# A change to a kernel

A Trainium2 kernel in raw Bass. Each change is traced through the code before it is run; then its result is given, and at the end why.

## The inputs

The reference program's inputs, by name, type and shape:

~~~text
x: float32 [1, 2048, 256]
ctx_1024: float32 [1, 1601, 256]
L0_attn_Wq: float32 [256, 256]
L0_attn_Wk: float32 [256, 256]
L0_attn_Wv: float32 [256, 256]
L0_attn_Wo: float32 [256, 256]
L0_xattn_Wq: float32 [256, 1024]
L0_xattn_bq: float32 [1024]
L0_xattn_Wk: float32 [256, 1024]
L0_xattn_bk: float32 [1024]
L0_xattn_Wv: float32 [256, 1024]
L0_xattn_bv: float32 [1024]
L0_xattn_Wo: float32 [1024, 256]
L0_xattn_bo: float32 [256]
L0_xattn_ln_gamma: float32 [256]
L0_xattn_ln_beta: float32 [256]
L0_ffn_kernel: bfloat16 [256, 256]
L0_ffn_input_scale: float32 [1]
L0_ffn_kernel_scale: float32 [1]
L0_ffn_bias: bfloat16 [256]
~~~

## The kernel

This version passes the check below. Parts that the changes do not touch are left out, as marked.

~~~python
from collections import namedtuple
from contextlib import ExitStack
import numpy as np
import concourse.bass as bass
from concourse import mybir
F32, F32R = mybir.dt.float32, mybir.dt.float32r
BF16, F16, I32 = mybir.dt.bfloat16, mybir.dt.float16, mybir.dt.int32
ALU, ACT, AX = mybir.AluOpType, mybir.ActivationFunctionType, mybir.AxisListType
P = 128
T, D, S = 2048, 256, 1601
NT = T // P
DC = D // P
H = 16
DH1, DH2 = D // H, 64
NS, NFULL = -(-S // P), S // P
SE = S + S % 2
# ... lines 17 to 30 stand in the diff
MINUS_POS, POS, ONES, ZEROS = 2 * H, 2 * H + 2, 2 * H + 4, 2 * H + 6
STACKED = 4 * DH1
NSTACK = 3
# ... lines 34 to 42 stand in the diff
LAST = S - LAST_AT
CROSS_CHUNKS = [[(0, QUARTER, QUARTER), (QUARTER, 2 * QUARTER, QUARTER)],
                [(2 * QUARTER, 2 * QUARTER + LAST + LAST % 2, LAST), (LAST_AT, LAST_AT + LAST + LAST % 2, LAST)]]
def slopes():
    return np.asarray([2.0 ** (-8.0 * h / H) for h in range(1, H + 1)], np.float32) * np.float32(4)
def alibi_rows():
    pos = np.arange(T, dtype=np.float32)
    whole = slopes()
# ... lines 51 to 63 left out
class Order:
# ... lines 65 to 68 left out
    def put(self, kind, *at, wide=0):
        self.stages.append(Stage(kind, at, self.uses))
        self.uses += wide
# ... lines 72 to 79 left out
    def sweep1(self, cross, h, at_once=False):
# ... lines 81 to 105 left out
    def sweep2(self, cross, h):
        def product():
            b, j, s = self.pending.pop(0)
            self.put("values", cross, h, b, j, s)
            if j == (NS if cross else TB * b + TB) - 1:
                self.put("finish", cross, h, b)
                if cross and h % GH == GH - 1:
                    self.after(3, lambda: self.group_out(h // GH, b))
                elif not cross and h == H - 1:
                    self.put("self_load", b)
                    self.after(3, lambda: self.self_out(b))
        def step(b, j):
            self.put("scores", cross, h, b, j, self.step)
            self.pending.append((b, j, self.step))
            self.step += 1
            if len(self.pending) > LAG:
                product()
            self.pass_step()
        def drain():
            while self.pending:
                product()
        steps = []
        for b in range(NB):
            for j in range(NS if cross else TB * b + TB):
                work = TB if cross else min(TB, TB * b + TB - j) + 1
                steps.append((work, lambda b=b, j=j: step(b, j), b))
        steps.append((1, drain, NB - 1))
        return steps
# ... lines 134 to 146 left out
    def tail(self, b):
        self.put("tail_load", b)
        wide = {"turn": 1, "product": 1}
        for n, kind in enumerate(("statistics", "add_norm", "to_fp8", "rounded", "turn", "product", "store")):
# ... lines 151 to 153 left out
    def project_pair(self, p, queries=True, keys=True):
# ... lines 155 to 157 left out
        if queries:
            steps += [(7, lambda b=b: self.put("project_queries", p, b, wide=1)) for b in range(2)]
            steps.append((0, lambda: self.put("pair_end", p)))
        return steps
    def head_operands(self, h):
# ... lines 163 to 170 stand in the diff
        for work, step, _ in main:
            while at < len(side) and start + (end - start) * side_done / side_whole <= done / whole:
                side_done += side[at][0]
                at += 1
                side[at - 1][1]()
            step()
            done += work
        for _, step in side[at:]:
            step()
# ... lines 180 to 190 left out
    def build(self):
        put = self.put
# ... lines 193 to 207 left out
        first = self.sweep1(False, 0, at_once=True)
# ... lines 209 to 213 left out
        for h in range(H):
# ... lines 215 to 220 left out
            elif h < H - 1:
                context = []
                if h == H - 2:
                    context = [(2, lambda b=b: put("context_turn", b, wide=1)) for b in range(-(-S // BQ))]
                    context += self.project_pair(0, queries=False)
# ... lines 226 to 234 stand in the diff
        for b in range(NB):
            put("resid_turn", b, wide=1)
        put("cross_fill", 1)
        put("resid_bias")
# ... lines 239 to 245 stand in the diff
                put("tail_weights_load")
            if h == H - 1:
                put("tail_weights")
            if h + 1 < H:
# ... lines 250 to 263 left out
class Room:
# ... lines 265 to 267 left out
        self.first = nc.sbuf_base - size
        self.at = 0
    def take(self, shape, dt):
        buf = self.nc.alloc_sbuf_tensor_at(f"{self.name}_{self.count}", [P, *shape], dt,
                                           offset=self.first + self.at)
        self.count += 1
        self.at += -(-int(np.prod(shape)) * mybir.dt.size(dt) // 32) * 32
        assert self.at <= self.size
        return buf[(slice(None),) * (len(shape) + 1)]
    def empty(self):
        self.at = 0
# ... lines 279 to 281 left out
        self.engine, self.past = engine, {}
    def wait_ge(self, sem, count):
        if self.past.get(id(sem), 0) < count:
            self.past[id(sem)] = count
            self.engine.wait_ge(sem, count)
class Steps:
    def __init__(self, sem):
        self.sem, self.count = sem, 0
    def on(self, ins):
        self.count += 1
        ins.then_inc(self.sem, 1)
        return self.count
# ... lines 294 to 296 left out
def _decoder(nc, ctx, A, out):
    def sb(name, shape, dt, stack=ctx):
        return stack.enter_context(nc.sbuf_tensor(name, shape, dt))
    def sem(name):
        return ctx.enter_context(nc.semaphore(name))
    order = Order()
    stages = order.stages
    use_of = {(s.kind, *s.at): s.use for s in stages}
# ... lines 305 to 310 left out
    negate_no, rows_no = {a: n for n, a in enumerate(negates)}, {a: n for n, a in enumerate(rows_at)}
    scores_at = [s.at for s in stages if s.kind == "scores"]
    values_at = [s.at for s in stages if s.kind == "values"]
    finish_no = {s.at: n for n, s in enumerate(s for s in stages if s.kind == "finish")}
# ... lines 315 to 322 stand in the diff
    x_in = [sem(f"x_in{i}") for i in range(2)]
    w_self_in, alibi_in, small_in = sem("w_self_in"), sem("alibi_in"), sem("small_in")
# ... lines 325 to 327 left out
    stack_in = [sem(f"stack_in{i}") for i in range(NSTACK)]
    shift_in = [[sem(f"shift_in{i}_{b}") for b in range(NB)] for i in range(NSTACK)]
    middle_out = [sem(f"middle_out{i}") for i in range(2)]
    stored = [sem(f"stored{i}") for i in range(2)]
# ... lines 332 to 350 stand in the diff
    y_scaled, y_biased, y_added = sem("y_scaled"), sem("y_biased"), sem("y_added")
    inverse_made, w8_scaled, w8_made = sem("inverse_made"), sem("w8_scaled"), sem("w8_made")
    dve_step, pool_step = sem("dve_step"), sem("pool_step")
    def full(use):
        return wide_full[use % 2], use // 2 + 1
    def free(use):
        return wide_free[use % 2], use // 2 + 1
# ... lines 358 to 363 left out
    meanvar = sb("meanvar", [P, NT, 2], F32)
    rstd = sb("rstd", [P, NT], F32)
    minus_half = sb("minus_half", [P, NT], F32)
    maxima = sb("maxima", [P, 2, NT, 2], F32)
# ... lines 368 to 378 stand in the diff
    o_t = sb("o_t", [P, DC, BQ], F32)
    wide = [ctx.enter_context(nc.psum_tensor(f"wide{i}", [P, 2 * BQ], F32)) for i in range(2)]
    scores = [ctx.enter_context(nc.psum_tensor(f"scores{i}", [P, BQ], F32)) for i in range(2)]
    sums = ctx.enter_context(nc.psum_tensor("sums", [P, 2, BQ], F32))
    parts_room = Room(nc, sb, "parts_room", 4 * DC * T * 4)
    stack_rooms = [Room(nc, sb, f"stack_room{i}", 2 * T * 4) for i in range(NSTACK)]
    s1 = ExitStack()
    wo1 = sb("wo1", [P, DC, D], F32, s1)
    part = {(n, p): parts_room.take([DC, T], F32R) for n in "qk" for p in ("hi", "lo")}
    projection_room = stack_rooms[-1]
    x_norm = [projection_room.take([TB, D], F32) for i in range(2)]
# ... lines 390 to 397 stand in the diff
    room = parts_room.empty()
    wq2, wk2 = ([room.take([DC, P], F32) for _ in range(2)] for _ in range(2))
    q_pair, k_pair = room.take([T], F32), room.take([SE], F32)
# ... lines 401 to 416 stand in the diff
    gamma, beta = norm_room.take([D], F32), norm_room.take([D], F32)
    bias8 = norm_room.take([D], BF16)
    w8_raw, w8 = norm_room.take([DC, D], BF16), norm_room.take([DC, D], BF16)
    x_bf, xq, y_bf = ([norm_room.take([HT, D], BF16) for _ in range(2)] for _ in range(3))
# ... lines 421 to 427 left out
    def tiles(b):
        return slice(TB * b, TB * b + TB)
# ... lines 430 to 433 left out
    def stacks_landed(h):
        return stack_in[h % NSTACK], 16 * (3 + 11 * (h // NSTACK + 1))
# ... lines 436 to 448 left out
    def tensor_program(engine):
        pe = Waiting(engine)
        def take(use):
            if use >= 2:
                pe.wait_ge(*free(use - 2))
            return wide[use % 2]
        def transposes(use, src, rows=BQ):
# ... lines 456 to 479 left out
        for kind, at, use in stages:
# ... lines 481 to 503 left out
            elif kind == "chunk":
# ... lines 505 to 518 left out
                for n, (b0, b1, real) in enumerate(todo[ch]):
                    masked = not cross and ch == len(todo) - 1 and n == len(todo[ch]) - 1
                    for j, (q, k) in enumerate(operands):
                        last = engine.matmul(slot[:, n * BQ:n * BQ + b1 - b0], q[:, i * P:(i + 1) * P],
                                             k[:, b0:b1], start=j == 0,
                                             stop=j == len(operands) - 1 and not masked)
                    if masked:
                        last = engine.matmul(slot[:, n * BQ + real - P:n * BQ + real], ident_bf[:, :],
                                             mask_rows[:, :], start=False, stop=True)
                last.then_inc(wide_full[use % 2], 1)
            elif kind == "rows":
                cross, h, b = at
                slot = take(use)
                pe.wait_ge(shift_ready, negate_no[at] + 1)
                engine.transpose(slot[0:TB, 0:P], shift[:, h % 2, tiles(b)],
                                 ident[:, :]).then_inc(wide_full[use % 2], 1)
            elif kind == "scores":
                cross, h, b, j, s = at
# ... lines 537 to 543 stand in the diff
                                  start=True, stop=False)
                    engine.matmul(slot[:kw, :], k_high[h % 2][:, j * P:j * P + kw], q_low[h % 2][:, block(b)],
                                  start=False, stop=True).then_inc(scored, 1)
                else:
                    q0 = max(b * BQ, j * P)
                    n = (b + 1) * BQ - q0
                    last = engine.matmul(slot[:, 0:n], k_stack[h % NSTACK][:, j * P:(j + 1) * P],
                                         q_stack[h % NSTACK][:, q0:q0 + n], start=True, stop=j < TB * b)
                    if j >= TB * b:
                        last = engine.matmul(slot[:, 0:P], ident_bf[:, :], mask_cols[:, :], start=False,
                                             stop=True)
                    last.then_inc(scored, 1)
# ... lines 556 to 588 stand in the diff
                transposes(use, o_self[:, tiles(at[0]), :])
            elif kind == "self_project":
                pe.wait_ge(*free(use_of["self_turn", at[0]]))
# ... lines 592 to 607 left out
            elif kind == "value_tiles":
                pair, t0 = at
                g, c0, wd = pair * HP // GH, (pair * HP % GH) * DH2, HP * DH2
                slot = take(use)
# ... lines 612 to 643 left out
            elif kind == "tail_product":
                b, i = at
                slot = take(use)
                pe.wait_ge(*free(use_of["tail_turn", b, i]))
                pe.wait_ge(w8_made, 1)
                for n in range(HT):
                    for kc in range(DC):
                        last = engine.matmul(slot[:, n * D:(n + 1) * D], xq_t[i][:, kc, n * P:(n + 1) * P],
                                             w8[:, kc, :], start=kc == 0, stop=kc == DC - 1)
                last.then_inc(wide_full[use % 2], 1)
    def scalar_program(engine):
        act = Waiting(engine)
        def turned(use, dst, rows=BQ):
            act.wait_ge(*full(use))
            engine.copy(dst, wide[use % 2][:, :].rearrange("p (c t) -> p c t", c=DC)[:, :, 0:rows]) \
                .then_inc(wide_free[use % 2], 1)
        for kind, at, use in stages:
            if kind == "turn":
                turned(use, norm_t[:, :, block(at[0])])
            elif kind == "queries_keys":
                b, = at
                for n, name in enumerate("qk"):
                    act.wait_ge(*full(use + n))
                    engine.copy(part[name, "hi"][:, :, block(b)],
                                wide[(use + n) % 2][:, :].rearrange("p (c t) -> p c t", c=DC)) \
# ... lines 669 to 681 stand in the diff
                act.wait_ge(*full(use))
                if n >= 2:
                    act.wait_ge(*shift_landed(*rows_at[n - 2]))
                engine.copy(shift_hi[:, b % 2, :], wide[use % 2][0:TB, 0:P]).then_inc(row_hi_made, 1)
            elif kind == "scores":
                cross, h, b, j, s = at
# ... lines 688 to 715 stand in the diff
                turned(use, o_t[:, :, :])
            elif kind == "context_turn":
# ... lines 718 to 720 left out
            elif kind in ("project_keys", "project_queries"):
                p, b = at
                dst, bias, n = (k_pair, bk2, S) if kind == "project_keys" else (q_pair, bq2, T)
                k0, k1 = 2 * b * BQ, min(n, 2 * (b + 1) * BQ)
                act.wait_ge(*full(use))
# ... lines 726 to 730 left out
                engine.activation(dst[:, k0:k1], wide[use % 2][:, 0:k1 - k0], ACT.Identity,
                                  bias=bias[:, p:p + 1]).then_inc(wide_free[use % 2], 1)
            elif kind == "resid_turn":
                turned(use, norm_t[:, :, block(at[0])])
            elif kind == "split_queries":
# ... lines 736 to 738 left out
                act.wait_ge(*free(use_of["project_queries", h // HP, 1]))
                if h >= 2:
                    act.wait_ge(scored, last_step(True, h - 2, NB - 1) + 1)
                engine.copy(q_dup[i][0:DH2, c], q_pair[r:r + DH2, c]).then_inc(q_hi_made, 1)
            elif kind == "split_keys":
                h, = at
                i, r = h % 2, (h % HP) * DH2
                act.wait_ge(cross_filled, i + 1)
                engine.copy(k_high[i][0:DH2, 0:S], k_pair[r:r + DH2, 0:S]).then_inc(k_hi_made, 1)
# ... lines 748 to 764 stand in the diff
                    act.wait_ge(*full(use_of["cross_project", g, b - 1]))
                elif g:
                    act.wait_ge(*full(use_of["cross_project", g - 1, NB - 1]))
                else:
                    act.wait_ge(*full(use_of["self_project", NB - 1]))
                turned(use, o_t[:, :, :])
            elif kind == "tail_weights":
                act.wait_ge(inverse_made, 1)
                act.wait_ge(q_lo_made, 2 * H)
                act.wait_ge(q_hi_made, 2 * H)
                engine.activation(quant_y[0], w8_raw.rearrange("p c n -> p (c n)"), ACT.Copy,
                                  scale=inv_scales[:, 1:2]).then_inc(w8_scaled, 1)
            elif kind == "tail_to_fp8":
# ... lines 778 to 782 left out
                engine.activation(quant_y[i], x_bf[i].rearrange("p t d -> p (t d)"), ACT.Copy,
                                  scale=inv_scales[:, 0:1]).then_inc(x_scaled, 1)
# ... lines 785 to 801 left out
    def vector_program(engine):
        dve = Waiting(engine)
        chain = Steps(dve_step)
        def after_last():
            dve.wait_ge(dve_step, chain.count)
# ... lines 807 to 836 left out
        for kind, at, use in stages:
            if kind == "norm":
# ... lines 839 to 841 left out
                if b >= X_NORM:
                    dve.wait_ge(*full(use_of["turn", b - X_NORM]))
                normalise(stats_of["norm", b], x_norm[b % X_NORM], x_blocks[b % 2], b)
            elif kind == "queries_keys":
                b, = at
                for n, name in enumerate("qk"):
                    dve.wait_ge(parts_hi, 2 * b + n + 1)
                    engine.tensor_tensor(part[name, "lo"][:, :, block(b)],
# ... lines 850 to 867 stand in the diff
                real = {real for _, _, real in segments}
                if len(real) == 1:
                    src = slot[:, :].rearrange("p (n k) -> p n k", k=BQ)[:, 0:len(segments), 0:real.pop()]
                    axes = AX.XY
                else:
                    src, axes = slot[:, 0:BQ + segments[1][2]], AX.X
                dve.wait_ge(consts_set, ALL_CONSTS)
                dve.wait_ge(*full(use))
                engine.tensor_reduce(maxima[:, h % 2, i, ch:ch + 1], src, axes, ALU.max) \
                    .then_inc(wide_free[use % 2], 1)
                newest_max = free(use)
            elif kind == "negate":
                cross, h, b = at
                dve.wait_ge(*newest_max)
# ... lines 882 to 894 stand in the diff
                dve.wait_ge(row_hi_made, n + 1)
                if n >= 2:
                    dve.wait_ge(*shift_landed(*rows_at[n - 2]))
# ... lines 898 to 928 stand in the diff
                dve.wait_ge(*full(use))
                dve.wait_ge(x_in[b % 2], 16 * (2 + b // 2 + 1))
                engine.tensor_tensor(rows[:, :, :], wide[use % 2][:, :].rearrange("p (t d) -> p t d", t=TB),
                                     rows[:, :, :], ALU.add).then_inc(wide_free[use % 2], 1)
            elif kind == "self_norm":
                b, = at
                dve.wait_ge(*free(use_of["self_project", b]))
                statistics(TB * b, TB, lambda t: x_blocks[b % 2][:, t, :])
                dve.wait_ge(scored, last_step(False, H - 3, NB - 1) + 1)
# ... lines 938 to 951 left out
            elif kind == "split_keys":
                h, = at
                i, r = h % 2, (h % HP) * DH2
                dve.wait_ge(*free(use_of["project_keys", h // HP, 1]))
                dve.wait_ge(cross_filled, i + 1)
# ... lines 957 to 961 left out
            elif kind == "value_tiles":
                pair, t0 = at
                g, c0, wd = pair * HP // GH, (pair * HP % GH) * DH2, HP * DH2
# ... lines 965 to 1008 stand in the diff
                dve.wait_ge(*full(use))
                dve.wait_ge(resid_biased, b + 1)
                if g:
                    dve.wait_ge(*free(use_of["cross_project", g - 1, b]))
                engine.tensor_tensor(rb, wide[use % 2][:, :].rearrange("p (t d) -> p t d", t=TB), rb, ALU.add) \
                    .then_inc(wide_free[use % 2], 1)
# ... lines 1015 to 1081 left out
    def pool_program(engine):
        pool = Waiting(engine)
        chain = Steps(pool_step)
        def after_last():
            pool.wait_ge(pool_step, chain.count)
# ... lines 1087 to 1095 left out
        engine.affine_select(out=mask_rows[:, :], in_=mask_rows[:, :], compare_op=ALU.is_ge, fill=MASKED, base=0,
                             pattern=[[-1, P]], channel_multiplier=1).then_inc(consts_set, 1)
        engine.affine_select(out=mask_cols[:, :], in_=mask_cols[:, :], compare_op=ALU.is_ge, fill=MASKED, base=0,
                             pattern=[[1, P]], channel_multiplier=-1).then_inc(consts_set, 1)
        pool.wait_ge(consts_set, ALL_CONSTS)
        for kind, at, use in stages:
            if kind in stats_kinds:
# ... lines 1103 to 1110 left out
                first, n = (TB * at[0], TB) if kind in ("norm", "self_norm") else (TB * at[0] + HT * at[1], HT)
# ... lines 1112 to 1116 left out
            elif kind == "fill":
                i, = at
                if i == NSTACK - 1:
                    for n in range(NB):
                        pool.wait_ge(*full(use_of["self_values", n]))
                engine.drain()
                chain.on(engine.memset(q_stack[i][STACKED:P, :].bitcast(F32), 0.0))
                after_last()
# ... lines 1125 to 1166 stand in the diff
                    pool.wait_ge(values_done, last_step(False, H - 1, NB - 1) + 1)
# ... lines 1168 to 1174 stand in the diff
                chain.on(engine.memset(k_both[i][:, S:SE].bitcast(F32), 0.0))
                after_last()
                chain.on(engine.memset(k_high[i][0:DH2, S:SE].bitcast(F32), 0.0))
# ... lines 1178 to 1180 left out
                engine.memset(k_high[i][DH2:DH2 + 2, :].bitcast(F32), 1.0).then_inc(cross_filled, 1)
                pool.wait_ge(cross_filled, i + 1)
            elif kind == "resid_bias":
                pool.wait_ge(bo2_in, 16)
                for b in range(NB):
                    rb = resid[:, tiles(b), :]
                    pool.wait_ge(*full(use_of["resid_turn", b]))
                    engine.tensor_tensor(rb, rb, bo2[:, :].unsqueeze(1).broadcast_to([P, TB, D]), ALU.add) \
                        .then_inc(resid_biased, 1)
            elif kind == "clear_rows":
                h, = at
                i = h % 2
                if h >= 2:
                    pool.wait_ge(scored, last_step(True, h - 2, NB - 1) + 1)
# ... lines 1195 to 1205 stand in the diff
                engine.tensor_tensor(y_bf[i], y_bf[i], bias8.unsqueeze(1).broadcast_to([P, HT, D]), ALU.add) \
                    .then_inc(y_biased, 1)
            elif kind == "tail_store" and at[0] < NB - 1:
# ... lines 1209 to 1211 left out
                engine.tensor_tensor(xr, xr, y_bf[i], ALU.add).then_inc(y_added, 1)
    def sync_program(engine):
        sp = Waiting(engine)
# ... lines 1215 to 1223 left out
        for kind, at, use in stages:
# ... lines 1225 to 1294 left out
            elif kind == "cross_start":
                sp.wait_ge(values_done, last_step(False, H - 1, NB - 1) + 1)
                sp.wait_ge(*full(use_of["self_project", NB - 1]))
                engine.dma_start(bo2[:, :], A["bo2"].partition_broadcast(P)).then_inc(bo2_in, 16)
            elif kind == "pair_end":
                p, = at
                if p + 2 < NP:
                    sp.wait_ge(*full(use_of["project_queries", p, 1]))
                    sp.wait_ge(*full(use_of["project_keys", p, 1]))
                    load_pair(p + 2)
            elif kind == "cross_project":
                g, b = at
# ... lines 1307 to 1313 stand in the diff
                    sp.wait_ge(*full(use_of["project_queries", p, 1]))
                for dst, name in ((gamma, "gamma"), (beta, "beta"), (bias8, "bias8"), (scales[:, 0:1], "s_in"),
                                  (scales[:, 1:2], "s_w")):
                    engine.dma_start(dst, A[name].partition_broadcast(P)).then_inc(tails_in, 16)
                engine.dma_start(w8_raw, by_chunk(A["w8"])).then_inc(tails_in, 16)
            elif kind == "tail_load":
                b, = at
                for i in range(2):
                    sp.wait_ge(middle_out[i], 32)
# ... lines 1323 to 1350 left out
def kernel(x, ctx_1024, L0_attn_Wq, L0_attn_Wk, L0_attn_Wv, L0_attn_Wo, L0_xattn_Wq, L0_xattn_bq,
# ... lines 1352 to 1369 left out
    ins = {n[:-5]: nc.dram_tensor(n, a.shape, mybir.dt.from_np(a.dtype), kind="ExternalInput").ap()
# ... lines 1371 to 1374 left out
~~~

## The check

Each version is built for the chip and then run in the instruction-level simulator with its race detector on. The run must end, and the outputs must be finite and agree with the reference within bounds. A version can fail by a data race, a semaphore race, a deadlock, NaN or inf, wrong values, a read of memory that it has not written, or a refusal by the build. The simulator fills memory that was never written with NaN and refuses most reads of bytes that still belong to an earlier tile.

## Change 1, to the kernel above

~~~diff
--- before.py
+++ after.py
@@ -17,14 +17,11 @@
 BQ = 512
 NB, TB = T // BQ, BQ // P
 LN_EPS = 1e-5
-POOL_EVERY = 2
 OPERANDS_LAG = 8
 ROWS_LAG = 3
 TAIL_AT, TAIL_APART = (1, 4, 7, 10, 13, 15, 17), 3
 LAG = 4
 MASKED = -1.0e30
-V_BITS = 13
-WEIGHT_BITS = 12
 FP8_MAX = 448.0
 FP8_MIN_NORMAL = 2.0 ** -6
 ROUND_TO_3_BITS = 1.5 * 2.0 ** 20
@@ -34,9 +31,8 @@
 HP = 2
 GH = D // DH2
 NG, NP = H // GH, H // HP
+LAST_VALUES = (NS - 1) // (2 * TB) * 2 * TB
 HT = TB // 2
-VW1, ONE1 = 3 * DH1 + 2, 2 * DH1
-VW2, ONE2 = 2 * DH2 + 2, DH2
 SELF_SCALE, CROSS_SCALE = 1.0 / DH1 ** 0.5, 1.0 / DH2 ** 0.5
 QUARTER = (SE // 4) // 2 * 2
 LAST_AT = (S - (S - 2 * QUARTER - (S - 2 * QUARTER) // 2)) // 2 * 2
@@ -163,8 +159,7 @@
         return [(0, lambda: self.put("clear_rows", h)), (2, lambda: self.put("split_queries", h, 0)),
                 (2, lambda: self.put("split_queries", h, 1)), (2, lambda: self.put("split_keys", h))]
     def head_values(self, pair):
-        return [(6, lambda t0=t0: self.put("value_tiles", pair, t0, wide=1)) for t0 in range(0, NS, 2 * TB)] \
-            + [(4, lambda: self.put("split_values", pair))]
+        return [(6, lambda t0=t0: self.put("value_tiles", pair, t0, wide=1)) for t0 in range(0, NS, 2 * TB)]
     def interleave(self, main, side, start=0.04, end=1.0):
         whole, side_whole = sum(m[0] for m in main), sum(w for w, _ in side) or 1
         at, done, side_done = 0, 0, 0
@@ -226,9 +221,7 @@
                 self.interleave(self.sweep2(False, h), self.mingled(self.sweep1(False, h + 1), context),
                                 start=0.0, end=0.92)
             else:
-                put("clear_pair")
-                *value_tiles, values_split = self.head_values(0)
-                self.interleave(self.sweep2(False, h), value_tiles)
+                self.interleave(self.sweep2(False, h), self.head_values(0))
         while self.soon:
             self.pass_step()
         put("cross_start")
@@ -239,7 +232,6 @@
         first = self.sweep1(True, 0, at_once=True)
         for _, s in self.project_pair(0, keys=False) + self.head_operands(0) + first[0]:
             s()
-        first[1].insert(0, values_split)
         for h in range(H):
             side = []
             if h == H - HP:
@@ -315,8 +307,6 @@
     step_of = {a[:4]: a[4] for a in scores_at}
     def keys_in(at):
         return min(P, S - at[3] * P) if at[0] else P
-    on_pool = [a[4] % POOL_EVERY == 0 and keys_in(a) == P for a in scores_at]
-    lo_before = np.cumsum([0] + on_pool).tolist()
     def last_step(cross, h, b):
         return step_of[cross, h, b, (NS if cross else TB * b + TB) - 1]
     consts_set = sem("consts_set")
@@ -332,19 +322,15 @@
     wide_full = [sem(f"wide_full{i}") for i in range(2)]
     wide_free = [sem(f"wide_free{i}") for i in range(2)]
     scored, values_done = sem("scored"), sem("values_done")
-    exp_hi, exp_full = sem("exp_hi"), sem("exp_full")
-    lo_dve, lo_pool = sem("lo_dve"), sem("lo_pool")
+    exp_done = sem("exp_done")
     shift_ready, row_hi_made = sem("shift_ready"), sem("row_hi_made")
-    sums_copied, recip_ready, block_done = sem("sums_copied"), sem("recip_ready"), sem("block_done")
+    block_done = sem("block_done")
     stats_ready, rstd_ready, normed = sem("stats_ready"), sem("rstd_ready"), sem("normed")
     parts_hi, parts_lo = sem("parts_hi"), sem("parts_lo")
-    v_first, v_second, v_split = sem("v_first"), sem("v_second"), sem("v_split")
     zero_filled = sem("zero_filled")
     added_self = sem("added_self")
     rows_cleared, q_hi_made, q_lo_made = sem("rows_cleared"), sem("q_hi_made"), sem("q_lo_made")
     k_hi_made, k_lo_made, k_own_made = sem("k_hi_made"), sem("k_lo_made"), sem("k_own_made")
-    pair_cleared, v_added, v_top_made, v_top_all = sem("pair_cleared"), sem("v_added"), sem("v_top_made"), sem("v_top_all")
-    v_scale_made, v_hi_made, v_lo_made = sem("v_scale_made"), sem("v_hi_made"), sem("v_lo_made")
     cross_filled, resid_biased, resid_added = sem("cross_filled"), sem("resid_biased"), sem("resid_added")
     beta_added, x_bf_made, x_scaled = sem("beta_added"), sem("x_bf_made"), sem("x_scaled")
     x_rounded, row_scale_made = sem("x_rounded"), sem("row_scale_made")
@@ -368,11 +354,8 @@
     shift = sb("shift", [P, 2, NT], F32)
     shift_hi = sb("shift_hi", [TB, 2, P], F32R)
     shift_lo = sb("shift_lo", [TB, 2, P], F32R)
-    w_full = [sb(f"w_full{i}", [P, BQ], F32) for i in range(4)]
-    w_hi = [sb(f"w_hi{i}", [P, BQ], F16) for i in range(LAG + 2)]
-    w_lo = [sb(f"w_lo{i}", [P, BQ], F16) for i in range(LAG + 2)]
-    NW, NF = len(w_hi), len(w_full)
-    o_sb = [sb(f"o_sb{i}", [P, TB, 2 * DH2 + 1], F32) for i in range(2)]
+    weights = [sb(f"weights{i}", [P, BQ], F32) for i in range(LAG + 4)]
+    NW = len(weights)
     recip = sb("recip", [P, 2, TB], F32)
     norm_room = Room(nc, sb, "norm_room", DC * T * 4)
     norm_t = norm_room.take([DC, T], F32)
@@ -390,8 +373,7 @@
     wq1, wk1, wv1 = (projection_room.take([DC, D], F32) for _ in range(3))
     projection_room.empty()
     q_stack, k_stack = zip(*[(room.take([T], F32R), room.take([T], F32R)) for room in stack_rooms])
-    v_self = sb("v_self", [P, NT, H, VW1], BF16, s1)
-    v_rest = o_t[:, :, :].rearrange("p c t -> p (c t)").rearrange("p (t d) -> p t d", t=TB)
+    v_self = sb("v_self", [P, NT, H, DH1 + 1], F32, s1)
     alibi = sb("alibi", [2 * H + 8, T], F32, s1)
     o_self = norm_t[:, :, :].rearrange("p c t -> p (c t)").rearrange("p (t d) -> p t d", t=NT)
     s1.close()
@@ -401,16 +383,13 @@
     wv2, wo2 = ([room.take([DC, D], F32) for _ in range(2)] for _ in range(2))
     bv2 = [room.take([D], F32) for _ in range(2)]
     bq2, bk2 = room.take([NP], F32), room.take([NP], F32)
-    v_pair = room.take([NS, HP * DH2], F32)
-    v_top, v_power = room.take([2], F32), room.take([2], F32)
-    v_scale, v_unscale = room.take([2], F32), room.take([2], F32)
     ctx_t = room.take([DC, SE], F32)
     o_cross = room.take([NT, D], F32)
     resid_room, *operand_rooms = [stack_rooms[h % NSTACK].empty() for h in range(H - NSTACK, H)]
     resid = resid_room.take([NT, D], F32)
     q_dup, q_low = zip(*[(r.take([T], F32R), r.take([T], F32R)) for r in operand_rooms])
     k_both, k_high, v_cross = zip(*[(sb(f"k_both{i}", [P, SE], F32R), sb(f"k_high{i}", [P, SE], F32R),
-                                     sb(f"v_cross{i}", [P, NS, HP, VW2], F16)) for i in range(2)])
+                                     sb(f"v_cross{i}", [P, NS, HP, DH2 + 1], F32)) for i in range(2)])
     bo2 = sb("bo2", [P, D], F32)
     middle = nc.dram_tensor("x_middle", (T, D), F32, kind="Internal").ap()
     norm_room.empty()
@@ -537,7 +516,7 @@
                 slot = scores[s % 2]
                 pe.wait_ge(*shift_landed(cross, h, b))
                 if s >= 2:
-                    pe.wait_ge(exp_full, s - 1)
+                    pe.wait_ge(exp_done, s - 1)
                 if cross:
                     kw = keys_in(at)
                     engine.matmul(slot[:kw, :], k_both[h % 2][:, j * P:j * P + kw], q_dup[h % 2][:, block(b)],
@@ -556,33 +535,24 @@
             elif kind == "values":
                 cross, h, b, j, s = at
                 kw, i = keys_in(at), s % NW
-                per_bank = 2 if cross else TB
+                n = finish_no[cross, h, b]
                 if cross:
-                    value = v_cross[h // HP % 2][:, j, h % HP, :]
-                    wide_n, narrow_n, last_j = 2 * DH2 + 1, DH2 + 1, NS - 1
-                    pe.wait_ge(v_lo_made, 2 * (h // HP + 1))
+                    value, width, last_j = v_cross[h // HP % 2][:, j, h % HP, :], DH2 + 1, NS - 1
+                    pe.wait_ge(*free(use_of["value_tiles", h // HP, LAST_VALUES]))
                     todo = [(t, t * P) for t in range(TB)]
                 else:
-                    value = v_self[:, j, h, :]
-                    wide_n, narrow_n, last_j = 3 * DH1 + 1, 2 * DH1 + 1, TB * b + TB - 1
-                    pe.wait_ge(v_split, NB)
+                    value, width, last_j = v_self[:, j, h, :], DH1 + 1, TB * b + TB - 1
+                    pe.wait_ge(*free(use_of["self_values", NB - 1]))
                     pe.wait_ge(consts_set, ALL_CONSTS + 1)
                     q0 = max(b * BQ, j * P)
                     todo = [(t, (TB * b + t) * P - q0) for t in range(TB) if TB * b + t >= j]
-                pe.wait_ge(exp_hi, s + 1)
-                if j == 0:
-                    pe.wait_ge(sums_copied, finish_no[cross, h, b])
+                pe.wait_ge(exp_done, s + 1)
+                if j == 0 and n >= 2:
+                    pe.wait_ge(block_done, n - 1)
                 for t, col in todo:
-                    o = sums[:, t // per_bank, (t % per_bank) * (BQ // per_bank):]
-                    engine.matmul(o[:, 0:wide_n], w_hi[i][:kw, col:col + P], value[:kw, 0:wide_n],
-                                  start=j == 0 and t % per_bank == 0, stop=False, skip_group_check=True)
-                    if (t, col) == todo[0]:
-                        if on_pool[s]:
-                            pe.wait_ge(lo_pool, lo_before[s + 1])
-                        else:
-                            pe.wait_ge(lo_dve, s + 1 - lo_before[s + 1])
-                    last = engine.matmul(o[:, 0:narrow_n], w_lo[i][:kw, col:col + P], value[:kw, 0:narrow_n],
-                                         start=False, stop=j == last_j, skip_group_check=True)
+                    last = engine.matmul(sums[:, n % 2, t * P:t * P + width], weights[i][:kw, col:col + P],
+                                         value[:kw, :], start=j == 0 and t == 0, stop=j == last_j,
+                                         skip_group_check=True)
                 last.then_inc(values_done, 1)
             elif kind == "self_turn":
                 pe.wait_ge(block_done, finish_no[False, H - 1, at[0]] + 1)
@@ -669,13 +639,10 @@
                         .then_inc(parts_hi, 1)
             elif kind == "self_values":
                 b, = at
-                vt = v_self[:, tiles(b), :, :]
                 act.wait_ge(*full(use))
-                engine.copy(vt[:, :, :, 0:DH1],
-                            wide[use % 2][:, :].rearrange("p (t h d) -> p t h d", t=TB, h=H)).then_inc(v_first, 1)
-                act.wait_ge(*free(use))
-                engine.copy(vt[:, :, :, DH1:2 * DH1],
-                            v_rest[:, :, :].rearrange("p t (h d) -> p t h d", h=H)).then_inc(v_second, 1)
+                engine.copy(v_self[:, tiles(b), :, 0:DH1],
+                            wide[use % 2][:, :].rearrange("p (t h d) -> p t h d", t=TB, h=H)) \
+                    .then_inc(wide_free[use % 2], 1)
             elif kind == "rows":
                 cross, h, b = at
                 n = rows_no[at]
@@ -688,28 +655,11 @@
                 kw = keys_in(at)
                 n = BQ if cross else (b + 1) * BQ - max(b * BQ, j * P)
                 scale = CROSS_SCALE if cross else SELF_SCALE
-                slot, i, f = scores[s % 2], s % NW, s % NF
                 act.wait_ge(scored, s + 1)
                 if s >= NW:
                     act.wait_ge(values_done, s - NW + 1)
-                engine.activation(w_hi[i][:kw, 0:n], slot[:kw, 0:n], ACT.Exp, scale=scale).then_inc(exp_hi, 1)
-                if s >= NF:
-                    if on_pool[s - NF]:
-                        act.wait_ge(lo_pool, lo_before[s - NF + 1])
-                    else:
-                        act.wait_ge(lo_dve, s - NF + 1 - lo_before[s - NF + 1])
-                engine.activation(w_full[f][:kw, 0:n], slot[:kw, 0:n], ACT.Exp, scale=scale) \
-                    .then_inc(exp_full, 1)
-            elif kind == "finish":
-                cross, h, b = at
-                n = finish_no[at]
-                width = 2 * DH2 + 1 if cross else 3 * DH1 + 1
-                src = sums[:, :, :].rearrange("p b (k n) -> p (b k) n", k=2)[:, 0:TB, 0:width] if cross \
-                    else sums[:, 0, :].rearrange("p (k n) -> p k n", k=TB)[:, :, 0:width]
-                act.wait_ge(values_done, last_step(cross, h, b) + 1)
-                if n >= 2:
-                    act.wait_ge(block_done, n - 1)
-                engine.copy(o_sb[n % 2][:, :, 0:width], src).then_inc(sums_copied, 1)
+                engine.activation(weights[s % NW][:kw, 0:n], scores[s % 2][:kw, 0:n], ACT.Exp, scale=scale) \
+                    .then_inc(exp_done, 1)
             elif kind == "self_turn":
                 if at[0]:
                     act.wait_ge(*full(use_of["self_project", at[0] - 1]))
@@ -748,17 +698,6 @@
                 if r:
                     act.wait_ge(k_lo_made, h + 1)
                     engine.copy(k_both[i][0:DH2, 0:S], k_pair[r:r + DH2, 0:S]).then_inc(k_hi_made, 1)
-            elif kind == "split_values":
-                pair, = at
-                i = pair % 2
-                whole = v_pair[:, :, :].rearrange("p t (h d) -> p t h d", h=HP)
-                act.wait_ge(v_scale_made, pair + 1)
-                act.wait_ge(cross_filled, i + 1)
-                if pair >= 2:
-                    act.wait_ge(values_done, last_step(True, HP * pair - 3, NB - 1) + 1)
-                for ta, tb in ((0, NS // 2), (NS // 2, NS)):
-                    engine.activation(v_cross[i][:, ta:tb, :, 0:DH2], whole[:, ta:tb], ACT.Copy,
-                                      scale=v_scale[:, i:i + 1]).then_inc(v_hi_made, 1)
             elif kind == "cross_turn":
                 g, b = at
                 if b:
@@ -850,18 +789,6 @@
                                          wide[(use + n) % 2][:, :].rearrange("p (c t) -> p c t", c=DC),
                                          part[name, "hi"][:, :, block(b)].bitcast(F32), ALU.subtract) \
                         .then_inc(wide_free[(use + n) % 2], 1)
-            elif kind == "self_values":
-                b, = at
-                vt = v_self[:, tiles(b), :, :]
-                rest4 = v_rest[:, :, :].rearrange("p t (h d) -> p t h d", h=H)
-                dve.wait_ge(v_first, b + 1)
-                if b:
-                    dve.wait_ge(v_split, b)
-                engine.tensor_tensor(rest4, wide[use % 2][:, :].rearrange("p (t h d) -> p t h d", t=TB, h=H),
-                                     vt[:, :, :, 0:DH1], ALU.subtract).then_inc(wide_free[use % 2], 1)
-                dve.wait_ge(v_second, b + 1)
-                engine.tensor_tensor(vt[:, :, :, ONE1 + 1:ONE1 + 1 + DH1], rest4, vt[:, :, :, DH1:2 * DH1],
-                                     ALU.subtract).then_inc(v_split, 1)
             elif kind == "chunk":
                 cross, h, i, ch = at
                 segments, slot = chunks_of(cross, i)[ch], wide[use % 2]
@@ -882,13 +809,8 @@
                 earlier = h - 2 if not cross or h >= 2 else H + h - 2
                 if cross or h >= 2:
                     dve.wait_ge(*full(use_of["rows", cross and h >= 2, earlier, b]))
-                chain.on(engine.tensor_reduce(shift[:, h % 2, tiles(b)], maxima[:, h % 2, tiles(b), :], AX.X,
-                                              ALU.max, negate=True))
-                after_last()
-                scale = CROSS_SCALE if cross else SELF_SCALE
-                engine.tensor_scalar(shift[:, h % 2, tiles(b)], shift[:, h % 2, tiles(b)],
-                                     float(WEIGHT_BITS * np.log(2.0) / scale), None, ALU.add) \
-                    .then_inc(shift_ready, 1)
+                engine.tensor_reduce(shift[:, h % 2, tiles(b)], maxima[:, h % 2, tiles(b), :], AX.X, ALU.max,
+                                     negate=True).then_inc(shift_ready, 1)
             elif kind == "rows":
                 cross, h, b = at
                 n = rows_no[at]
@@ -898,31 +820,25 @@
                 engine.tensor_tensor(shift_lo[:, b % 2, :], wide[use % 2][0:TB, 0:P],
                                      shift_hi[:, b % 2, :].bitcast(F32), ALU.subtract) \
                     .then_inc(wide_free[use % 2], 1)
-            elif kind == "scores":
-                cross, h, b, j, s = at
-                if not on_pool[s]:
-                    kw = keys_in(at)
-                    n = BQ if cross else (b + 1) * BQ - max(b * BQ, j * P)
-                    dve.wait_ge(exp_full, s + 1)
-                    if s >= NW:
-                        dve.wait_ge(values_done, s - NW + 1)
-                    engine.tensor_tensor(w_lo[s % NW][:kw, 0:n], w_full[s % NF][:kw, 0:n],
-                                         w_hi[s % NW][:kw, 0:n], ALU.subtract).then_inc(lo_dve, 1)
             elif kind == "finish":
                 cross, h, b = at
                 n = finish_no[at]
-                one = DH2 if cross else ONE1
-                dve.wait_ge(sums_copied, n + 1)
-                if n >= 2:
-                    dve.wait_ge(block_done, n - 1)
-                last = engine.reciprocal(recip[:, b % 2, :], o_sb[n % 2][:, :, one])
+                dh = DH2 if cross else DH1
+                src = sums[:, n % 2, :].rearrange("p (t d) -> p t d", t=TB)
+                dve.wait_ge(values_done, last_step(cross, h, b) + 1)
+                chain.on(engine.reciprocal(recip[:, b % 2, :], src[:, :, dh]))
+                after_last()
                 if cross:
-                    chain.on(last)
-                    after_last()
-                    i = h // HP % 2
-                    last = engine.tensor_scalar(recip[:, b % 2, :], recip[:, b % 2, :], v_unscale[:, i:i + 1],
-                                                None, ALU.mult)
-                last.then_inc(recip_ready, 1)
+                    g, c0 = h // GH, (h % GH) * DH2
+                    dst = o_cross[:, tiles(b), c0:c0 + DH2]
+                    dve.wait_ge(*full(use_of["context_turn", NB - 1]))
+                    if g:
+                        dve.wait_ge(*full(use_of["cross_turn", g - 1, b]))
+                else:
+                    dst = o_self[:, tiles(b), h * DH1:(h + 1) * DH1]
+                    dve.wait_ge(*full(use_of["self_values", NB - 1]))
+                engine.tensor_tensor(dst, src[:, :, 0:dh], recip[:, b % 2, :].unsqueeze(2).broadcast_to([P, TB, dh]),
+                                     ALU.mult).then_inc(block_done, 1)
             elif kind == "self_project":
                 b, = at
                 rows = x_blocks[b % 2]
@@ -965,44 +881,16 @@
                 end = min(t0 + 2 * TB, NS)
                 dve.wait_ge(*full(use))
                 dve.wait_ge(w_cross_in[g % 2], 48 * (g // 2 + 1))
-                dve.wait_ge(pair_cleared, 1)
-                if pair:
-                    dve.wait_ge(v_lo_made, 2 * pair)
-                    dve.wait_ge(v_hi_made, 2 * pair)
+                if pair >= 2:
+                    dve.wait_ge(values_done, last_step(True, HP * pair - 3, NB - 1) + 1)
                 for kw, ta, tb in ((P, t0, min(end, NFULL)), (S - NFULL * P, NFULL, end)):
                     if ta < tb:
-                        bias = bv2[g % 2][:kw, c0:c0 + wd].unsqueeze(1).broadcast_to([kw, tb - ta, wd])
+                        bias = bv2[g % 2][:kw, c0:c0 + wd].rearrange("p (h d) -> p h d", h=HP) \
+                            .unsqueeze(1).broadcast_to([kw, tb - ta, HP, DH2])
                         src = wide[use % 2][:kw, (ta - t0) * wd:(tb - t0) * wd] \
-                            .rearrange("p (t d) -> p t d", d=wd)
-                        last = engine.tensor_tensor(v_pair[:kw, ta:tb, :], src, bias, ALU.add)
+                            .rearrange("p (t h d) -> p t h d", h=HP, d=DH2)
+                        last = engine.tensor_tensor(v_cross[pair % 2][:kw, ta:tb, :, 0:DH2], src, bias, ALU.add)
                 last.then_inc(wide_free[use % 2], 1)
-            elif kind == "split_values":
-                pair, = at
-                i = pair % 2
-                dve.wait_ge(*free(use_of["value_tiles", pair, (NS - 1) // (2 * TB) * 2 * TB]))
-                engine.tensor_reduce(v_top[:, 0:1], v_pair[:, :, :], AX.XY, ALU.max,
-                                     apply_absolute_value=True).then_inc(v_top_made, 1)
-                pw, sc, un = (v[:, i:i + 1] for v in (v_power, v_scale, v_unscale))
-                dve.wait_ge(v_top_all, pair + 1)
-                if pair >= 2:
-                    dve.wait_ge(values_done, last_step(True, HP * pair - 3, NB - 1) + 1)
-                    dve.wait_ge(recip_ready, finish_no[True, HP * pair - 3, NB - 1] + 1)
-                    dve.wait_ge(v_hi_made, 2 * pair)
-                chain.on(engine.tensor_scalar(pw, v_top[:, 1:2], 2.0 ** -100, None, ALU.max))
-                after_last()
-                chain.on(engine.tensor_scalar(pw.bitcast(I32), pw.bitcast(I32), 0x7F800000, None,
-                                              ALU.bitwise_and))
-                after_last()
-                chain.on(engine.tensor_scalar(un, pw, 2.0 ** -V_BITS, None, ALU.mult))
-                after_last()
-                engine.reciprocal(sc, un).then_inc(v_scale_made, 1)
-                dve.wait_ge(v_scale_made, pair + 1)
-                whole = v_pair[:, :, :].rearrange("p t (h d) -> p t h d", h=HP)
-                for n, (ta, tb) in enumerate(((0, NS // 2), (NS // 2, NS))):
-                    dve.wait_ge(v_hi_made, 2 * pair + n + 1)
-                    engine.scalar_tensor_tensor(v_cross[i][:, ta:tb, :, ONE2 + 1:ONE2 + 1 + DH2],
-                                                whole[:, ta:tb], sc, v_cross[i][:, ta:tb, :, 0:DH2],
-                                                ALU.mult, ALU.subtract).then_inc(v_lo_made, 1)
             elif kind == "cross_project":
                 g, b = at
                 rb = resid[:, tiles(b), :]
@@ -1125,42 +1013,7 @@
                 engine.memset(k_stack[i][STACKED:P, :].bitcast(F32), 0.0).then_inc(zero_filled, 1)
                 pool.wait_ge(zero_filled, i + 1)
             elif kind == "self_ones":
-                engine.memset(v_self[:, :, :, ONE1:ONE1 + 1], 1.0).then_inc(consts_set, 1)
-            elif kind == "scores":
-                cross, h, b, j, s = at
-                if on_pool[s]:
-                    n = BQ if cross else (b + 1) * BQ - max(b * BQ, j * P)
-                    pool.wait_ge(exp_full, s + 1)
-                    if s >= NW:
-                        pool.wait_ge(values_done, s - NW + 1)
-                    engine.tensor_tensor(w_lo[s % NW][:, 0:n], w_full[s % NF][:, 0:n], w_hi[s % NW][:, 0:n],
-                                         ALU.subtract).then_inc(lo_pool, 1)
-            elif kind == "finish":
-                cross, h, b = at
-                n = finish_no[at]
-                dh, parts = (DH2, (DH2 + 1,)) if cross else (DH1, (DH1, 2 * DH1 + 1))
-                buf = o_sb[n % 2]
-                pool.wait_ge(sums_copied, n + 1)
-                for at_ in parts:
-                    chain.on(engine.tensor_tensor(buf[:, :, 0:dh], buf[:, :, 0:dh], buf[:, :, at_:at_ + dh], ALU.add))
-                    after_last()
-                pool.wait_ge(recip_ready, n + 1)
-                if cross:
-                    g, c0 = h // GH, (h % GH) * DH2
-                    dst = o_cross[:, tiles(b), c0:c0 + DH2]
-                    pool.wait_ge(*full(use_of["context_turn", NB - 1]))
-                    if g:
-                        pool.wait_ge(*full(use_of["cross_turn", g - 1, b]))
-                else:
-                    dst = o_self[:, tiles(b), h * DH1:(h + 1) * DH1]
-                    pool.wait_ge(*full(use_of["self_values", NB - 1]))
-                engine.tensor_tensor(dst, buf[:, :, 0:dh],
-                                     recip[:, b % 2, :].unsqueeze(2).broadcast_to([P, TB, dh]), ALU.mult) \
-                    .then_inc(block_done, 1)
-            elif kind == "clear_pair":
-                for h in range(H - NSTACK, H):
-                    pool.wait_ge(*stacks_landed(h))
-                engine.memset(v_pair[:, NS - 1, :], 0.0).then_inc(pair_cleared, 1)
+                engine.memset(v_self[:, :, :, DH1:DH1 + 1], 1.0).then_inc(consts_set, 1)
             elif kind in ("cross_start", "cross_fill"):
                 i = 0 if kind == "cross_start" else 1
                 if kind == "cross_start":
@@ -1168,7 +1021,7 @@
                     pool.wait_ge(*full(use_of["self_project", NB - 1]))
                     pool.wait_ge(scored, last_step(False, H - 1, NB - 1) + 1)
                 engine.drain()
-                chain.on(engine.memset(v_cross[i][:, :, :, ONE2:ONE2 + 1], 1.0))
+                chain.on(engine.memset(v_cross[i][:, :, :, DH2:DH2 + 1], 1.0))
                 after_last()
                 chain.on(engine.memset(q_low[i][DH2:P, :].bitcast(F32), 0.0))
                 after_last()
@@ -1195,11 +1048,6 @@
                 engine.drain()
                 engine.memset(q_low[i][DH2:DH2 + 2, :].bitcast(F32), 0.0).then_inc(rows_cleared, 1)
                 pool.wait_ge(rows_cleared, h + 1)
-            elif kind == "split_values":
-                pair, = at
-                pool.wait_ge(v_top_made, pair + 1)
-                engine.partition_all_reduce(v_top[:, 1:2], v_top[:, 0:1], P, bass.bass_isa.ReduceOp.max) \
-                    .then_inc(v_top_all, 1)
             elif kind == "tail_product" and at[0] < NB - 1:
                 b, i = at
                 pool.wait_ge(*free(use))
@@ -1307,7 +1155,7 @@
                 if b == NB - 1 and g + 2 < NG:
                     sp.wait_ge(*full(use))
                     for p in range(g * GH // HP, (g + 1) * GH // HP):
-                        sp.wait_ge(*free(use_of["value_tiles", p, (NS - 1) // (2 * TB) * 2 * TB]))
+                        sp.wait_ge(*free(use_of["value_tiles", p, LAST_VALUES]))
                     load_group(g + 2)
             elif kind == "tail_weights_load":
                 for p in range(NP):
~~~

### Trace

1. Hunks in diff order.
- Constants: `POOL_EVERY`, `V_BITS`, `WEIGHT_BITS`, `VW1`, `VW2` go; `LAST_VALUES` = 12 // 8 * 8 = 8.
- Order: `split_values` and `clear_pair` go; both pair-0 `value_tiles` stay interleaved with `sweep2(False, H-1)`.
- Semaphores: `exp_hi`/`exp_full` become `exp_done`; `lo_*`, `sums_copied`, `recip_ready`, `v_*` and `pair_cleared` go.
- SBUF: `weights` of 8 fp32 buffers replaces `w_full`, `w_hi`, `w_lo`, `o_sb`; `v_self` is [16, 16, 17] fp32; `v_pair` goes; `v_cross` is [13, 2, 65] fp32.
- PE: one fp32 matmul per tile into `sums[:, n % 2, ...]`.
- ACT: one exp; copies `v_self` directly; its finish goes.
- DVE: negate in one instruction; finish from PSUM; `value_tiles` writes `v_cross[pair % 2]`.
- Pool: the self ones column moves to `DH1`, the cross one stays at `DH2`; subtraction, finish, reduce and clear go.
- SP: index renamed.

2. Constants and space. LAG + 4 gives NW = 8. Weights take 8 * 2048 = 16384 bytes, against 8192 + 12288 + 4128 removed. Growth is negative, so no space sum is due.

3. Scores and exp. At s = 2, PE waits `exp_done` 1, which is exp 0, the previous user of `scores[0]`. At s = 8, ACT waits `values_done` 1, so `weights[0]` has been read. For general s the counts s - 1 and s - 7 fit in the same way. Values step s waits `exp_done` s + 1. These are closed by `act.wait_ge(values_done, s - NW + 1)` and its partners.

4. PSUM. Bank n % 2 holds columns t * 128 to t * 128 + 64 at most, ending at 449 of 512. `start=j == 0 and t == 0` clears the bits of the whole bank once, and t = 1..3 then overwrite; this is one of the idioms that the Trainium skill's PSUM page allows. For n = 2, PE waits `block_done` 1, meaning finish 0. For n = 63 it waits 62, finish 61, the last user of bank 1. DVE reads one bank while PE writes the other.

5. Finish on DVE. The reciprocal is followed by `after_last()`, so the read of `recip` is ordered. The multiply takes one PSUM input and one SBUF input, which is legal. Could the reciprocal of n + 2 overwrite `recip[b % 2]` before multiply n has finished? It waits on the values of block n + 2, whose first matmul waited `block_done` n + 1. The slot is therefore free.

6. Lost waits of `clear_pair`: it held Pool until the last stacks had landed, protecting `v_pair` in `parts_room`. `v_pair` is gone. DVE's finish writes `o_cross` only after cross values complete, which follow all self matmuls on PE. Where PE waits for the stacks is in left-out lines.

7. `v_cross` ones: PE's cross values no longer wait `v_lo_made`. The memset of column 64 precedes `cross_filled`; `split_keys` waits `cross_filled, i + 1`, and cross scores need those keys. How PE waits for the keys is unprinted, though its operands come from there. For pair >= 2, DVE waits the last values of pair - 2.

8. Who owns the `v_cross[0]` bytes when pair-0 `value_tiles` runs? `wo1`, `v_self` and `alibi` are entered on `s1`. `s1.close()` runs, then `k_both0`, `k_high0`, `v_cross0` are allocated on `ctx`, reusing that stack space. From the start of `wo1`, ignoring small padding: `wo1` 0–2048, `v_self` 2048–19456 (16 * 16 * 17 * 4 = 17408), `alibi` 19456–27648. The new tenants: `k_both0` 0–6408, `k_high0` 6408–12816, `v_cross0` 12816–19576 (13 * 2 * 65 * 4 = 6760). So `v_cross0` lies on `v_self` offsets from 10768 to its end: about j = 9 head 14 through j = 15 head 15.

9. Is `v_self` dead by then? No: `self.interleave(self.sweep2(False, h), self.head_values(0))` puts these stages inside self head 15, which reads `v_self[:, j, 15, :]` for j up to 15. DVE's guards are `full(use)`, `w_cross_in`, and `values_done` only `if pair >= 2`. For pair 0 nothing waits for the end of self values. Pool's `cross_start` does wait `last_step(False, H - 1, NB - 1) + 1`, but that does not guard DVE's pair-0 `value_tiles`. Formerly DVE wrote `v_pair`, and ACT wrote `v_cross` after `cross_filled`.

10. Positions. Step works are 14, 34, 54, 74 for b = 0..3, plus 1: 177. Tile 0 goes in at 4 %, after work 9, before any head-15 values (lag 4). Tile 8 goes in at 52 %, after work 93, before step j = 9 of b = 2. Tile 0 covers `v_self` offsets 10768–14928, which hold head 15 of j = 9, 10, 11, 12. For j = 10, head 15 is at 11900–11968, which is float 283 of `v_cross0`, column 23 of a 65-wide row, inside the written columns 0–63. Tile 8 covers 14928–17408: head 15 of j = 13, 14, 15. Blocks b = 2 and b = 3 read all this later.

11. Is this an unordered pair, or an ordered overwrite? Earlier reads by head 14 are drained on PE before the `value_tiles` matmul. The skill's TensorE page has matmuls completing in program order, so `full(use)` orders them before the DVE write. The first overlapped read, (15, b = 2, j = 9), follows `block_done` 61 waited at j = 0, from finish n = 60, which is behind tile 0 on DVE's FIFO. So the write precedes the read.

12. Tile 8: b = 3 at j = 0 waits only finish n = 61, which stands before tile 8 in the DVE stream. However, finish of b = 2 comes when b = 3 reaches step j = 3, and `self_out(2)` is scheduled three passes on. If `self_turn` is put there, PE waits `block_done` for b = 2, which is behind tile 8, long before the values of j = 13. The body of `self_out` is left out, so some chance of an unordered pair remains.

13. Consequence: head 15 of self attention multiplies context projections instead of self values in rows j = 9..15, and ones column 16 is overwritten too where covered, so the denominators are wrong. The bytes are written, finite fp32. Queries from 1152 on get a wrong head, which the output projection spreads over their rows.

14. Ranking: the overwrite of live `v_self` is certain by stage order. Printed waits order tile 0's write before its reads, so a race report is less likely than wrong numbers; a race through tile 8 is the second candidate, and an infinite quotient the third. The forecast is a failure by finite wrong values.

Verdict before the run: it gives wrong values (chance of passing: 4 in 100).

### Result

The version read memory that it had not written, or went out of bounds.

~~~text
RuntimeError: Attempt to read data for sbuf tensor v_self (id: 52) accessed memory that's potentially conflicting with
  - v_cross0 (line 291, 
~~~

## Trying a fix

Steps 8 to 10 found this fault. `v_self`, named in the message, is read by self head 15 on bytes that DVE's pair-0 `value_tiles` had already taken for `v_cross0`. The message is cut after "line 291", so it gives no offset or `value_tiles` index.

~~~diff
--- before.py
+++ after.py
@@ -222,5 +222,5 @@
                                 start=0.0, end=0.92)
             else:
-                self.interleave(self.sweep2(False, h), self.head_values(0))
+                self.interleave(self.sweep2(False, h), [])
         while self.soon:
             self.pass_step()
@@ -231,5 +231,5 @@
         put("resid_bias")
         first = self.sweep1(True, 0, at_once=True)
-        for _, s in self.project_pair(0, keys=False) + self.head_operands(0) + first[0]:
+        for _, s in self.head_values(0) + self.project_pair(0, keys=False) + self.head_operands(0) + first[0]:
             s()
         for h in range(H):
@@ -882,4 +882,5 @@
                 dve.wait_ge(*full(use))
                 dve.wait_ge(w_cross_in[g % 2], 48 * (g // 2 + 1))
+                dve.wait_ge(cross_filled, pair % 2 + 1)
                 if pair >= 2:
                     dve.wait_ge(values_done, last_step(True, HP * pair - 3, NB - 1) + 1)
~~~

Both pair-0 tiles now follow `cross_start`, and DVE waits `cross_filled`, which Pool raises only after the last self `values_done`. They still precede cross head 0, so PE's wait on `LAST_VALUES` can be met. No space is added. The new wait needs only earlier stages, so a deadlock is unlikely. The remaining risks are a left-out wait tied to the old position and a fault in the cross phase that the refused read hid. A pass is likely. Chance of passing: 82 in 100.

The patched version passed the check.

The pass confirms that pair 0's `value_tiles` was the write over live `v_self`; the patched version was not run on a chip. The patch cures the fault: both tiles now follow self attention. It gives up their overlap with self head 15, which the kernel had before change 1. DVE already waits for the last self `values_done` in its `finish`, so the added `cross_filled` wait may be spare for pair 0; no run tested it alone.

## Why change 1 failed

The deciding rule is stated in the check: most reads of bytes that still belong to an earlier tile are refused. It falls on the name through which bytes are read, whatever values they hold. Before the change DVE wrote `v_pair` in `parts_room`, and ACT wrote `v_cross` only after `cross_filled`, behind Pool's wait in `cross_start`. A chip would be harmed: by the code's order head 15 multiplies context projections.

The trace in hindsight. Steps 8 to 10 reached the cause, and recounting confirms 10768, 14928, 177, 9 and 93. Step 13 went wrong in what it drew from "The bytes are written, finite fp32.", which is true in itself. It took written bytes to be readable under any name, and step 14 built its forecast of "a failure by finite wrong values" on that.

Steps 9 to 11 had shown head 15 reading `v_self` after a write through `v_cross0`. With the check's text above the diff, that gives a refusal at the read, before any output exists to compare.

Step 11's order (write before read) held and pointed the same way. Step 12's possible race through tile 8 is not shown by the run. The patched version lacks it, since both tiles stand after the last self values in every engine's order. Step 6 is right that the waits of `clear_pair` were not needed for `v_pair` any more, and the patched version passes without them.

To carry over. When a write is moved earlier or straight into its final buffer, check which allocation held those bytes before and whether its last read is waited for. Under this check, most reads through the old name after such a write are refused before they can give a wrong value.
